# Thinning of semaphore waits in the per-slot loop (gather, square, transpose, multiply), with the tensor engine's first block peeled

A Trainium2 kernel in raw Bass, reviewed for correctness before it was run.

## The reference

~~~python
import numpy as np
import jax
import jax.numpy as jnp
def _softmax(x, axis=-1):
    return jax.nn.softmax(x, axis=axis)
def _gelu(x):
    return jax.nn.gelu(x, approximate=True)
def _silu(x):
    return jax.nn.silu(x)
def _sigmoid(x):
    return jax.nn.sigmoid(x)
def _layernorm(x, axis=-1, eps=1e-05):
    m = jnp.mean(x, axis=axis, keepdims=True)
    v = jnp.var(x, axis=axis, keepdims=True)
    return (x - m) / jnp.sqrt(v + eps)
def _scatter_add(tgt, idx, src, axis=0):
    return tgt.at[idx].add(src)
def _segment_sum(src, seg, n):
    return jax.ops.segment_sum(src, seg, n)
kernel_name = 'mk_rec_standalone_d1_rec_r8_9dac78'
def setup_inputs(seed: int=0):
    np.random.seed(seed)
    _w = jnp.asarray
    def _rec_inputs():
        import jax
        import jax.numpy as jnp
        _rk = jax.random.key(seed)
        r_cont_feats = -0.000692196 + 0.998807 * jax.random.normal(jax.random.fold_in(_rk, 1), (2048, 13), jnp.float32)
        r_cat_feats = jnp.stack([jax.random.randint(jax.random.fold_in(jax.random.fold_in(_rk, 2), 0), (2048,), 0, 99999, jnp.int32), jax.random.randint(jax.random.fold_in(jax.random.fold_in(_rk, 2), 1), (2048,), 0, 12499, jnp.int32), jax.random.randint(jax.random.fold_in(jax.random.fold_in(_rk, 2), 2), (2048,), 4, 99997, jnp.int32), jax.random.randint(jax.random.fold_in(jax.random.fold_in(_rk, 2), 3), (2048,), 2, 99997, jnp.int32), jax.random.randint(jax.random.fold_in(jax.random.fold_in(_rk, 2), 4), (2048,), 1, 99988, jnp.int32), jax.random.randint(jax.random.fold_in(jax.random.fold_in(_rk, 2), 5), (2048,), 1, 99996, jnp.int32), jax.random.randint(jax.random.fold_in(jax.random.fold_in(_rk, 2), 6), (2048,), 12, 99997, jnp.int32), jax.random.randint(jax.random.fold_in(jax.random.fold_in(_rk, 2), 7), (2048,), 17, 99995, jnp.int32), jax.random.randint(jax.random.fold_in(jax.random.fold_in(_rk, 2), 8), (2048,), 0, 99998, jnp.int32), jax.random.randint(jax.random.fold_in(jax.random.fold_in(_rk, 2), 9), (2048,), 0, 99998, jnp.int32), jax.random.randint(jax.random.fold_in(jax.random.fold_in(_rk, 2), 10), (2048,), 3, 99993, jnp.int32), jax.random.randint(jax.random.fold_in(jax.random.fold_in(_rk, 2), 11), (2048,), 0, 99993, jnp.int32), jax.random.randint(jax.random.fold_in(jax.random.fold_in(_rk, 2), 12), (2048,), 1, 99988, jnp.int32), jax.random.randint(jax.random.fold_in(jax.random.fold_in(_rk, 2), 13), (2048,), 0, 99997, jnp.int32), jax.random.randint(jax.random.fold_in(jax.random.fold_in(_rk, 2), 14), (2048,), 3, 99993, jnp.int32), jax.random.randint(jax.random.fold_in(jax.random.fold_in(_rk, 2), 15), (2048,), 10, 99994, jnp.int32), jax.random.randint(jax.random.fold_in(jax.random.fold_in(_rk, 2), 16), (2048,), 10, 99998, jnp.int32), jax.random.randint(jax.random.fold_in(jax.random.fold_in(_rk, 2), 17), (2048,), 18, 99979, jnp.int32), jax.random.randint(jax.random.fold_in(jax.random.fold_in(_rk, 2), 18), (2048,), 1, 99996, jnp.int32), jax.random.randint(jax.random.fold_in(jax.random.fold_in(_rk, 2), 19), (2048,), 6, 99987, jnp.int32), jax.random.randint(jax.random.fold_in(jax.random.fold_in(_rk, 2), 20), (2048,), 6, 12500, jnp.int32), jax.random.randint(jax.random.fold_in(jax.random.fold_in(_rk, 2), 21), (2048,), 2, 12500, jnp.int32), jax.random.randint(jax.random.fold_in(jax.random.fold_in(_rk, 2), 22), (2048,), 7, 12498, jnp.int32), jax.random.randint(jax.random.fold_in(jax.random.fold_in(_rk, 2), 23), (2048,), 2, 99999, jnp.int32), jax.random.randint(jax.random.fold_in(jax.random.fold_in(_rk, 2), 24), (2048,), 29, 99990, jnp.int32), jax.random.randint(jax.random.fold_in(jax.random.fold_in(_rk, 2), 25), (2048,), 10, 99986, jnp.int32)], axis=1)
        return (r_cont_feats, r_cat_feats)
    r_cont_feats, r_cat_feats = _rec_inputs()
    def _L0_rec_setup():
        import jax, jax.numpy as jnp
        import numpy as np
        B, F_CAT, F_CONT, V, D = (2048, 26, 13, 12500, 64)
        H1, H2 = (1024, 512)
        IN_DIM = (F_CAT + F_CONT) * D
        BN_EPS = 1e-05
        def _batchnorm(x, g, b):
            mu = jnp.mean(x, axis=0)
            var = jnp.mean((x - mu) ** 2, axis=0)
            return g * (x - mu) * jax.lax.rsqrt(var + BN_EPS) + b
        key = jax.random.key(seed)
        ks = jax.random.split(key, 20)
        s = 0.05
        return {'cat_feats': jax.random.randint(ks[0], (B, F_CAT), 0, V), 'cont_feats': jax.random.normal(ks[1], (B, F_CONT), jnp.float32), 'bias': jax.random.normal(ks[2], (1,), jnp.float32), 'cat_t1': jax.random.normal(ks[3], (F_CAT, V), jnp.float32) * s, 'cat_t2': jax.random.normal(ks[4], (F_CAT, V, D), jnp.float32) * s, 'cont_t1': jax.random.normal(ks[5], (F_CONT,), jnp.float32) * s, 'cont_t2': jax.random.normal(ks[6], (F_CONT, D), jnp.float32) * s, 'W1': jax.random.normal(ks[7], (IN_DIM, H1), jnp.float32) * (1.0 / np.sqrt(IN_DIM)), 'b1': jnp.zeros((H1,), jnp.float32), 'g1': jnp.ones((H1,), jnp.float32), 'be1': jnp.zeros((H1,), jnp.float32), 'W2': jax.random.normal(ks[8], (H1, H2), jnp.float32) * (1.0 / np.sqrt(H1)), 'b2': jnp.zeros((H2,), jnp.float32), 'g2': jnp.ones((H2,), jnp.float32), 'be2': jnp.zeros((H2,), jnp.float32), 'W3': jax.random.normal(ks[9], (H2, 1), jnp.float32) * (1.0 / np.sqrt(H2)), 'b3': jnp.zeros((1,), jnp.float32)}
    _L0_rec_all = _L0_rec_setup()
    _L0_rec_in = {k: v for k, v in _L0_rec_all.items() if k in ('bias', 'cat_t1', 'cat_t2', 'cont_t1', 'cont_t2', 'W1', 'b1', 'g1', 'be1', 'W2', 'b2', 'g2', 'be2', 'W3', 'b3')}
    del _L0_rec_all
    return {'r_cont_feats': r_cont_feats, 'r_cat_feats': r_cat_feats, 'L0_rec_bias': _L0_rec_in['bias'], 'L0_rec_cat_t1': _L0_rec_in['cat_t1'], 'L0_rec_cat_t2': _L0_rec_in['cat_t2'], 'L0_rec_cont_t1': _L0_rec_in['cont_t1'], 'L0_rec_cont_t2': _L0_rec_in['cont_t2'], 'L0_rec_W1': _L0_rec_in['W1'], 'L0_rec_b1': _L0_rec_in['b1'], 'L0_rec_g1': _L0_rec_in['g1'], 'L0_rec_be1': _L0_rec_in['be1'], 'L0_rec_W2': _L0_rec_in['W2'], 'L0_rec_b2': _L0_rec_in['b2'], 'L0_rec_g2': _L0_rec_in['g2'], 'L0_rec_be2': _L0_rec_in['be2'], 'L0_rec_W3': _L0_rec_in['W3'], 'L0_rec_b3': _L0_rec_in['b3']}
def reference(r_cont_feats, r_cat_feats, L0_rec_bias, L0_rec_cat_t1, L0_rec_cat_t2, L0_rec_cont_t1, L0_rec_cont_t2, L0_rec_W1, L0_rec_b1, L0_rec_g1, L0_rec_be1, L0_rec_W2, L0_rec_b2, L0_rec_g2, L0_rec_be2, L0_rec_W3, L0_rec_b3):
    import jax
    import jax.numpy as jnp
    def _L0_rec_ref(cat_feats, cont_feats, bias, cat_t1, cat_t2, cont_t1, cont_t2, W1, b1, g1, be1, W2, b2, g2, be2, W3, b3):
        import jax, jax.numpy as jnp
        import numpy as np
        B, F_CAT, F_CONT, V, D = (2048, 26, 13, 12500, 64)
        H1, H2 = (1024, 512)
        IN_DIM = (F_CAT + F_CONT) * D
        BN_EPS = 1e-05
        def _batchnorm(x, g, b):
            mu = jnp.mean(x, axis=0)
            var = jnp.mean((x - mu) ** 2, axis=0)
            return g * (x - mu) * jax.lax.rsqrt(var + BN_EPS) + b
        fidx = jnp.arange(F_CAT)[None, :]
        first_cat = cat_t1[fidx, cat_feats]
        first_cont = cont_t1[None, :] * cont_feats
        fm_first = jnp.sum(first_cat, axis=1) + jnp.sum(first_cont, axis=1)
        emb_cat = cat_t2[fidx, cat_feats]
        emb_cont = cont_t2[None, :, :] * cont_feats[:, :, None]
        E = jnp.concatenate([emb_cat, emb_cont], axis=1)
        s = jnp.sum(E, axis=1)
        fm_second = 0.5 * jnp.sum(s * s - jnp.sum(E * E, axis=1), axis=1)
        deep = E.reshape(E.shape[0], -1)
        h = jax.nn.relu(_batchnorm(deep @ W1 + b1, g1, be1))
        h = jax.nn.relu(_batchnorm(h @ W2 + b2, g2, be2))
        deep_out = (h @ W3 + b3)[:, 0]
        out_pos = jax.nn.sigmoid(bias + fm_first + fm_second + deep_out)[:, None]
        return jnp.concatenate([1.0 - out_pos, out_pos], axis=1)
    y = _L0_rec_ref(r_cat_feats, r_cont_feats, L0_rec_bias, L0_rec_cat_t1, L0_rec_cat_t2, L0_rec_cont_t1, L0_rec_cont_t2, L0_rec_W1, L0_rec_b1, L0_rec_g1, L0_rec_be1, L0_rec_W2, L0_rec_b2, L0_rec_g2, L0_rec_be2, L0_rec_W3, L0_rec_b3)
    return y
_drawn_inputs = setup_inputs
def setup_inputs(seed=0):
    import zlib
    import numpy as np
    out = dict(_drawn_inputs(seed))
    spreads = {'L0_rec_b1': (0.0, 0.8),
     'L0_rec_g1': (1.0, 0.558),
     'L0_rec_be1': (0.0, 0.729),
     'L0_rec_b2': (0.0, 0.8),
     'L0_rec_g2': (1.0, 0.6),
     'L0_rec_be2': (0.0, 0.8)}
    factors = {}
    for name, (base, spread) in spreads.items():
        noise = np.random.default_rng([zlib.crc32(name.encode()), seed]).standard_normal(out[name].shape)
        drawn = base * np.exp(spread * noise) if base else spread * noise
        out[name] = jnp.asarray(drawn.astype(out[name].dtype))
    for name, factor in factors.items():
        out[name] = (out[name] * factor).astype(out[name].dtype)
    return out
~~~

## The kernel before

This version passed the check below.

~~~python
from contextlib import ExitStack
import concourse.bass as bass
from concourse import mybir
BATCH, CAT, CONT, VOCAB, DIM = 2048, 26, 13, 12500, 64
H1, H2 = 1024, 512
P = 128
EPS = 1e-5
TILES = BATCH // P
BT = 2
BLOCKS = TILES // BT
BC = BT * P
KT = CAT // 2
ROW = DIM + 1
PAIR = 2 * ROW
C1 = H1 // P
C2 = H2 // P
ACC_BANKS = C1 * BC // 512
TP = 3
CONT_KT = -(-CONT // 2)
NB2 = 512
LEAD = 2
ONE_AHEAD, CAUGHT_UP = 3, 7
AHEAD = 3
AHEAD_FIRST = 5
WARM_PRODUCTS = 11
BETWEEN = 2
ADDED_BY_PE = 1
N2 = BATCH // NB2
EMPTY = 1
NORM_PARTS = [(0, 1), (1, 2), (2, 4), (4, 6), (6, 8)]
FM_STEPS = 7
ADDED_EARLY = 8
PAR = 2 * C1 + 4 * C2 + 2
CROWS = CONT + 1
def build(nc, table, cat, cont_t, cont_tab, cont_diag, w1, w2, b1_row, params, out):
    f32, f32r = mybir.dt.float32, mybir.dt.float32r
    i32, bf16 = mybir.dt.int32, mybir.dt.bfloat16
    ACT, ALU, AX = mybir.ActivationFunctionType, mybir.AluOpType, mybir.AxisListType
    ds = bass.ds
    base = -(-nc.sbuf_base // 32) * 32
    cursor = [base]
    def place(name, shape, dtype, size=4):
        n = size
        for d in shape[1:]:
            n *= d
        t = nc.alloc_sbuf_tensor_at(name, shape, dtype, offset=cursor[0])
        cursor[0] += -(-n // 32) * 32
        assert cursor[0] <= nc.sbuf_usable_end, (name, cursor[0])
        return t
    w1_at = cursor[0]
    w1_sb = place("w1_sb", [P, KT, H1], f32)
    h1 = place("h1", [P, C1, BATCH], f32)
    emb = place("emb", [P, BT, KT * PAIR], f32)
    x_sb = place("x_sb", [P, KT, BC], f32)
    w2raw = place("w2raw", [P, C1, H2], f32)
    w2hi = place("w2hi", [P, C1, H2], f32r)
    w2lo = place("w2lo", [P, C1, H2], f32r)
    m_sb = place("m_sb", [CROWS, H1], f32)
    cont_sb = place("cont_sb", [CROWS, BC], f32)
    cont_sq = place("cont_sq", [CONT, BC], f32)
    ctab = place("ctab", [CONT, ROW], f32)
    ctab_sq = place("ctab_sq", [CONT, DIM], f32)
    cnorm = place("cnorm", [CONT, 1], f32)
    diag = place("diag", [P, CONT_KT * CONT], f32)
    idx_all = place("idx_all", [P, (TILES + BT) * CAT], i32)
    idx_off = place("idx_off", [P, CAT], i32)
    idx_now = place("idx_now", [P, BT, CAT], i32)
    ident = place("ident", [P, P], f32)
    par = place("par", [P, PAR], f32)
    junk = place("junk", [P, P], bf16, 2)
    misc_sb = place("misc_sb", [P, BT, ROW + 1], f32)
    last_tot = place("last_tot", [P, BT, PAIR], f32)
    last_add = place("last_add", [P, BT, PAIR], f32)
    ssum = place("ssum", [P, BT, DIM], f32)
    ssum_sq = place("ssum_sq", [P, BT, DIM], f32)
    lin0 = place("lin0", [P, BT], f32)
    lin1 = place("lin1", [P, BT], f32)
    lin = place("lin", [P, TILES], f32)
    ssq = place("ssq", [P, TILES], f32)
    esq = place("esq", [P, TILES, KT], f32)
    eps = place("eps", [P, 1], f32)
    warm = place("warm", [P, 1], f32)
    stats1 = place("stats1", [P, C1, BLOCKS, 6], f32)
    mv1 = place("mv1", [P, C1, 2], f32)
    bn1 = place("bn1", [P, 5, C1], f32)
    kt_bytes = H1 * 4
    hhi = nc.alloc_sbuf_tensor_at("hhi", [P, C1, NB2], f32r, offset=w1_at)
    hlo = nc.alloc_sbuf_tensor_at("hlo", [P, C1, NB2], f32r, offset=w1_at + 4 * kt_bytes)
    hfull = nc.alloc_sbuf_tensor_at("hfull", [P, 2, NB2], f32, offset=w1_at + 8 * kt_bytes)
    cursor[0] = w1_at + 9 * kt_bytes
    esq_sum = place("esq_sum", [P, TILES], f32)
    fm_a = place("fm_a", [P, TILES], f32)
    fm_b = place("fm_b", [P, TILES], f32)
    fm = place("fm", [P, TILES], f32)
    stats2 = place("stats2", [P, C2, N2, 6], f32)
    mv2 = place("mv2", [P, C2, 2], f32)
    bn2 = place("bn2", [P, 5, C2], f32)
    prob = place("prob", [P, TILES, 2], f32)
    ones = place("ones", [P, 1], f32)
    out_shift = place("out_shift", [P, 1], f32)
    raw = h1[:, :, :].rearrange("p c (s n) -> p (c s) n", n=H1)
    STD, RSTD, SCALE, MEAN_SCALE, SHIFT = range(5)
    g1, be1 = (par[:, i * C1:(i + 1) * C1] for i in range(2))
    b2, g2, be2, w3 = (par[:, 2 * C1 + i * C2:2 * C1 + (i + 1) * C2] for i in range(4))
    bias_col, b3_col = par[:, PAR - 2:PAR - 1], par[:, PAR - 1:PAR]
    with ExitStack() as ctx:
        bank = [ctx.enter_context(nc.psum_tensor(f"bank{i}", [P, 512], f32)) for i in range(8)]
        acc = [bank[c * BC // 512][:, c * BC % 512:c * BC % 512 + BC] for c in range(C1)]
        tp = [bank[ACC_BANKS + i][:, 0:BC] for i in range(TP)]
        z = bank[4][:, 0:TILES]
        misc = bank[ACC_BANKS][:, BC:BC + BT * 128].rearrange("p (j c) -> p j c", j=BT)
        tot = bank[ACC_BANKS + TP][:, 0:BT * PAIR].rearrange("p (j c) -> p j c", j=BT)
        def sem(name):
            return ctx.enter_context(nc.semaphore(name))
        idx_first, idx_in, par_in, diag_in, ctab_in = sem("idx_first"), sem("idx_in"), sem("par_in"), sem("diag_in"), sem("ctab_in")
        b1_in, cont_ones = sem("b1_in"), sem("cont_ones")
        wc_in = [sem(f"wc_in{j}") for j in range(CONT_KT)]
        w1_in = [sem(f"w1_in{k}") for k in range(KT)]
        cont_in = sem("cont_in")
        off_made, ident_zero, ident_made = sem("off_made"), sem("ident_zero"), sem("ident_made")
        idx_step = sem("idx_step")
        idx_ready = sem("idx_ready")
        gathered = [sem(f"gathered{k}") for k in range(KT)]
        slot_open = sem("slot_open")
        m_done, m_ready = sem("m_done"), sem("m_ready")
        cnorm_ready, cont_sq_ready, cont_used = sem("cnorm_ready"), sem("cont_sq_ready"), sem("cont_used")
        transposed, x_ready = sem("transposed"), sem("x_ready")
        acc_full = sem("acc_full")
        acc_free = [sem(f"acc_free{m}") for m in range(ACC_BANKS)]
        squared, summed = sem("squared"), sem("summed")
        misc_full, misc_read = sem("misc_full"), sem("misc_read")
        fm_step = sem("fm_step")
        stats1_done, mean1_ready = sem("stats1_done"), sem("mean1_ready")
        std1_ready, norm1_ready = sem("std1_ready"), sem("norm1_ready")
        norm_step = sem("norm_step")
        eps_ready = sem("eps_ready")
        w2_in, w2hi_ready, w2_ready = sem("w2_in"), sem("w2hi_ready"), sem("w2_ready")
        h_high, h_full, h_split = sem("h_high"), sem("h_full"), sem("h_split")
        h_used = [sem(f"h_used{k}") for k in range(C1 - 1)]
        acc2_full, acc2_free = sem("acc2_full"), sem("acc2_free")
        stats2_done, mean2_ready = sem("stats2_done"), sem("mean2_ready")
        std2_ready, norm2_ready = sem("std2_ready"), sem("norm2_ready")
        fin_step = sem("fin_step")
        out2_ready, u_ready = sem("out2_ready"), sem("u_ready")
        ones_ready, shift_ready = sem("ones_ready"), sem("shift_ready")
        fm_ready, z_done, prob_ready, neg_ready = (
            sem("fm_ready"), sem("z_done"), sem("prob_ready"), sem("neg_ready"))
        out_done = sem("out_done")
        def x_done(b, k):
            return b * KT + (k + 1 + TP)
        def tp_free(b, k):
            if k >= TP:
                return x_done(b, k - TP)
            return b * KT + (k if k else TP)
        def bank2(n, m):
            return bank[(n + 1) % 2 * C2 + m][:, :]
        W2_AT = {k: k - LEAD for k in range(LEAD, C1 + LEAD)}
        NEXT_AT = {1: 0, 3: 1}
        block = ctx.enter_context(nc.Block())
        @block.sync
        def _(sp):
            first = BT * CAT
            sp.dma_start(idx_all[:, 0:first], cat[:, 0:first]).then_inc(idx_first, 16)
            sp.dma_start(idx_all[:, first:TILES * CAT], cat[:, first:]).then_inc(idx_in, 16)
            rows = w1[CAT * DIM:, :]
            for j in range(CONT_KT):
                held = min(P, CONT * DIM - j * P)
                sp.dma_start(raw[0:held, j, :], rows[j * P:j * P + held, :]).then_inc(wc_in[j], 16)
            sp.wait_ge(cont_ones, 1)
            sp.dma_start(cont_sb[0:CONT, :], cont_t[:, 0:BC]).then_inc(cont_in, 16)
            for k in range(KT):
                sp.dma_start(w1_sb[:, k, :], w1[k * P:(k + 1) * P, :]).then_inc(w1_in[k], 16)
            with sp.Fori(1, BLOCKS) as b:
                sp.wait_ge(cont_used, b + EMPTY)
                sp.dma_start(cont_sb[0:CONT, :], cont_t[:, ds(b * BC, BC)]).then_inc(cont_in, 16)
            for k in range(C1):
                sp.dma_start(w2raw[:, k, :], w2[k * P:(k + 1) * P, :]).then_inc(w2_in, 16)
            sp.wait_ge(neg_ready, 1)
            sp.wait_ge(prob_ready, 1)
            sp.dma_start(out, prob[:, :, :].rearrange("p t c -> p (t c)")).then_inc(out_done, 16)
            sp.wait_ge(out_done, 16)
        @block.gpsimd
        def _(pool):
            nc.gpsimd.iota(idx_off[:, :], pattern=[[VOCAB, CAT]], base=0,
                           channel_multiplier=0).then_inc(off_made, 1)
            nc.gpsimd.memset(ident[:, :], 1.0).then_inc(ident_zero, 1)
            pool.wait_ge(ident_zero, 1)
            nc.gpsimd.affine_select(out=ident[:, :], in_=ident[:, :], compare_op=ALU.is_equal, fill=0.0,
                                    base=0, pattern=[[-1, P]], channel_multiplier=1).then_inc(ident_made, 1)
            def gather(b, ahead):
                for k in range(KT):
                    pool.wait_ge(transposed, b * KT + (KT + k + 1 - ahead))
                    pool.wait_ge(idx_ready, b * KT + (k + 1))
                    pool.wait_ge(summed, b * KT + (k + 1))
                    pool.wait_ge(squared, b * (BT * KT) + BT * (k + 1))
                    pool.sem_inc(slot_open, 1)
                    for j in range(BT):
                        for half in range(2):
                            at = k * PAIR + half * ROW
                            f = 2 * k + half
                            nc.gpsimd.indirect_dma_start(
                                out=emb[:, j, at:at + ROW], out_offset=None, in_=table,
                                in_offset=bass.IndirectOffsetOnAxis(ap=idx_now[:, j, f:f + 1], axis=0),
                            ).then_inc(gathered[k], 16)
            gather(0, AHEAD_FIRST)
            with pool.Fori(1, BLOCKS) as b:
                gather(b, AHEAD)
        @block.scalar
        def _(act):
            act.dma_start(diag[:, :], cont_diag).then_inc(diag_in, 16)
            act.dma_start(ctab[:, :], cont_tab).then_inc(ctab_in, 16)
            act.dma_start(par[:, :], params).then_inc(par_in, 16)
            act.dma_start(m_sb[CONT:CROWS, :], b1_row).then_inc(b1_in, 16)
            for free in acc_free:
                act.sem_inc(free, EMPTY)
            act.sem_inc(squared, BT * KT)
            act.sem_inc(x_ready, TP)
            act.wait_ge(ctab_in, 16)
            nc.scalar.activation(ctab_sq[:, :], ctab[:, 0:DIM], ACT.Square,
                                 accum_out=cnorm[:, :]).then_inc(cnorm_ready, 1)
            act.wait_ge(m_done, 1)
            for half in range(2):
                nc.scalar.activation(m_sb[0:CONT, half * 512:(half + 1) * 512], bank[half][0:CONT, :],
                                     ACT.Copy).then_inc(m_ready, 1)
            act.wait_ge(par_in, 16)
            def x_copy(b, k):
                act.wait_ge(transposed, (b + 1) * KT + (k + 1))
                nc.scalar.activation(x_sb[:, k, :], tp[k % TP], ACT.Copy).then_inc(x_ready, 1)
            def square(b, k):
                act.wait_ge(gathered[k], 16 * 2 * BT * (b + 1))
                for j in range(BT):
                    act.wait_ge(squared, (b + 1) * (BT * KT) + (BT * k + j))
                    nc.scalar.activation(junk[:, :], emb[:, j, k * PAIR + 1:k * PAIR + 1 + P], ACT.Square,
                                         accum_out=esq[:, ds(b * BT + j, 1), k]).then_inc(squared, 1)
            def sums_out(b, m):
                act.wait_ge(acc_full, b * ACC_BANKS + (m + 1 + EMPTY))
                nc.scalar.activation(h1[:, 2 * m:2 * m + 2, ds(b * BC, BC)],
                                     bank[m][:, :].rearrange("p (c n) -> p c n", n=BC),
                                     ACT.Copy).then_inc(acc_free[m], 1)
            def last_sums_out(m):
                act.wait_ge(stats1_done, C1 * (BLOCKS - 1) + 2 * m + 2)
                sums_out(BLOCKS - 1, m)
            def cont_squares(b):
                act.wait_ge(cont_in, 16 * (b + 1))
                nc.scalar.activation(cont_sq[:, :], cont_sb[0:CONT, :], ACT.Square).then_inc(cont_sq_ready, 1)
            cont_squares(0)
            for k in range(LEAD):
                square(0, k)
                x_copy(0, k)
            with act.Fori(0, BLOCKS - 1) as b:
                for k in range(LEAD, KT):
                    square(b, k)
                    x_copy(b, k)
                    if k == KT // 2:
                        cont_squares(b + 1)
                for m in range(ACC_BANKS):
                    sums_out(b, m)
                    if m in NEXT_AT:
                        square(b + 1, NEXT_AT[m])
                        x_copy(b + 1, NEXT_AT[m])
            b = BLOCKS - 1
            for k in range(LEAD, KT):
                x_copy(b, k)
                if k < ADDED_EARLY:
                    square(b, k)
                if k in W2_AT:
                    i = W2_AT[k]
                    act.wait_ge(w2_in, 16 * C1)
                    nc.scalar.activation(w2hi[:, i, :], w2raw[:, i, :], ACT.Copy).then_inc(w2hi_ready, 1)
            act.wait_ge(eps_ready, 1)
            nc.scalar.activation(warm[:, :], eps[:, :], ACT.Sqrt)
            def std(bn, mv, lo, hi, mean_ready, std_ready):
                act.wait_ge(mean_ready, hi)
                nc.scalar.activation(bn[:, STD, lo:hi], mv[:, lo:hi, 1], ACT.Sqrt,
                                     bias=eps[:, :]).then_inc(std_ready, 1)
            def std1(part_no):
                std(bn1, mv1, *NORM_PARTS[part_no], mean1_ready, std1_ready)
            def hidden_high(n, k):
                src = h1[:, k, n * NB2:(n + 1) * NB2]
                if n >= 1:
                    if k < C1 - 1:
                        act.wait_ge(h_used[k], n)
                    else:
                        act.wait_ge(acc2_full, n * C2)
                nc.scalar.activation(hhi[:, k, :], src, ACT.Relu, bias=bn1[:, SHIFT, k:k + 1],
                                     scale=bn1[:, SCALE, k:k + 1]).then_inc(h_high, 1)
            def hidden_full(n, k):
                i = n * C1 + k
                if i >= 2:
                    act.wait_ge(h_split, i - 1)
                nc.scalar.activation(hfull[:, i % 2, :], h1[:, k, n * NB2:(n + 1) * NB2], ACT.Relu,
                                     bias=bn1[:, SHIFT, k:k + 1],
                                     scale=bn1[:, SCALE, k:k + 1]).then_inc(h_full, 1)
            def sums2_out(n, m):
                act.wait_ge(stats2_done, n * C2 + m + 1)
                nc.scalar.activation(h1[:, m, n * NB2:(n + 1) * NB2], bank2(n, m), ACT.Identity,
                                     bias=b2[:, m:m + 1]).then_inc(acc2_free, 1)
            std1(0)
            act.wait_ge(norm1_ready, 1)
            hidden_high(0, 0)
            std1(1)
            hidden_full(0, 0)
            act.wait_ge(norm1_ready, 2)
            hidden_high(0, 1)
            hidden_full(0, 1)
            std1(2)
            last_sums_out(0)
            act.wait_ge(norm1_ready, 3)
            hidden_high(0, 2)
            hidden_full(0, 2)
            last_sums_out(1)
            std1(3)
            hidden_high(0, 3)
            hidden_full(0, 3)
            act.wait_ge(norm1_ready, 4)
            hidden_high(0, 4)
            hidden_full(0, 4)
            std1(4)
            last_sums_out(2)
            hidden_high(0, 5)
            hidden_full(0, 5)
            last_sums_out(3)
            act.wait_ge(norm1_ready, 5)
            for k in range(6, C1):
                hidden_high(0, k)
                hidden_full(0, k)
            for k in range(ADDED_EARLY, KT):
                square(b, k)
            for n in range(1, N2):
                for k in range(C1):
                    hidden_high(n, k)
                    hidden_full(n, k)
                for m in range(C2):
                    sums2_out(n - 1, m)
            def out2(m, n):
                act.wait_ge(acc2_free, (N2 - 1) * C2 + (m + 1 if n == N2 - 1 else 0))
                x = h1[:, m, n * NB2:(n + 1) * NB2]
                nc.scalar.activation(x, x, ACT.Relu, bias=bn2[:, SHIFT, m:m + 1],
                                     scale=bn2[:, SCALE, m:m + 1]).then_inc(out2_ready, 1)
            for m in range(C2 - 1):
                std(bn2, mv2, m, m + 1, mean2_ready, std2_ready)
                sums2_out(N2 - 1, m)
                act.wait_ge(norm2_ready, m + 1)
                for n in range(N2):
                    out2(m, n)
            m = C2 - 1
            std(bn2, mv2, m, m + 1, mean2_ready, std2_ready)
            act.wait_ge(norm2_ready, m + 1)
            for n in range(N2 - 1):
                out2(m, n)
            act.wait_ge(shift_ready, 1)
            nc.scalar.activation(h1[:, m, (N2 - 1) * NB2:], bank2(N2 - 1, m), ACT.Relu, bias=out_shift[:, :],
                                 scale=bn2[:, SCALE, m:m + 1]).then_inc(out2_ready, 1)
            nc.scalar.activation(warm[:, :], eps[:, :], ACT.Sigmoid)
            act.wait_ge(z_done, 1)
            nc.scalar.activation(prob[:, :, 1], z, ACT.Sigmoid).then_inc(prob_ready, 1)
        @block.vector
        def _(dve):
            for free in (misc_read, fm_step):
                dve.sem_inc(free, EMPTY)
            dve.sem_inc(summed, KT)
            nc.vector.memset(eps[:, :], EPS).then_inc(eps_ready, 1)
            nc.vector.memset(idx_all[:, TILES * CAT:], 0)
            nc.vector.memset(cont_sb[:, :], 1.0).then_inc(cont_ones, 1)
            count = [0]
            def counted(ins):
                count[0] += 1
                ins.then_inc(idx_step, 1)
                dve.wait_ge(idx_step, count[0])
            SCRATCH_KT = 4
            def find_rows(t0, t1):
                cols = slice(t0 * CAT, t1 * CAT)
                x = idx_all[:, cols]
                w = emb[:, 1, SCRATCH_KT * PAIR:][:, cols]
                counted(nc.vector.tensor_scalar(w, x, 0, VOCAB, ALU.is_lt, ALU.mult))
                counted(nc.vector.tensor_tensor(w, w, x, ALU.add))
                counted(nc.vector.tensor_scalar(w, w, 0, VOCAB - 1, ALU.max, ALU.min))
                dve.wait_ge(off_made, 1)
                counted(nc.vector.tensor_tensor(x.rearrange("p (t f) -> p t f", f=CAT),
                                                w.rearrange("p (t f) -> p t f", f=CAT),
                                                idx_off[:, :].unsqueeze(1).to_broadcast([P, t1 - t0, CAT]),
                                                ALU.add))
            def stage_indices(k, first_tile):
                src = idx_all[:, :].rearrange("p (t f) -> p t f", f=CAT)
                nc.vector.tensor_copy(idx_now[:, :, 2 * k:2 * k + 2],
                                      src[:, ds(first_tile, BT), 2 * k:2 * k + 2]).then_inc(idx_ready, 1)
            dve.wait_ge(idx_first, 16)
            find_rows(0, BT)
            for k in range(SCRATCH_KT):
                stage_indices(k, 0)
            dve.wait_ge(idx_in, 16)
            find_rows(BT, TILES)
            for k in range(SCRATCH_KT, KT):
                stage_indices(k, 0)
            def add_up(b, k):
                rows = emb[:, :, k * PAIR:(k + 1) * PAIR]
                dve.wait_ge(gathered[k], 16 * 2 * BT * (b + 1))
                if k == 0:
                    nc.vector.tensor_copy(tot, rows).then_inc(summed, 1)
                else:
                    dve.wait_ge(summed, (b + 1) * KT + k)
                    nc.vector.tensor_tensor(tot, rows, tot, ALU.add).then_inc(summed, 1)
            def keep_misc(b):
                dve.wait_ge(misc_full, b + 1)
                dve.wait_ge(x_ready, x_done(b, 0))
                nc.vector.tensor_copy(misc_sb[:, :, :], misc[:, :, 0:ROW + 1]).then_inc(misc_read, 1)
            def fm_terms(b, tot):
                def done_steps(n):
                    dve.wait_ge(fm_step, FM_STEPS * b + (n + EMPTY))
                dve.wait_ge(misc_read, b + (1 + EMPTY))
                nc.vector.tensor_tensor(ssum[:, :, :], tot[:, :, 1:1 + DIM], misc_sb[:, :, 0:DIM],
                                        ALU.add).then_inc(fm_step, 1)
                nc.vector.tensor_tensor(lin0[:, :], tot[:, :, 0], misc_sb[:, :, DIM],
                                        ALU.add).then_inc(fm_step, 1)
                done_steps(2)
                nc.vector.tensor_tensor(ssum[:, :, :], tot[:, :, 1 + DIM:1 + P], ssum[:, :, :],
                                        ALU.add).then_inc(fm_step, 1)
                nc.vector.tensor_tensor(lin1[:, :], tot[:, :, PAIR - 1], lin0[:, :], ALU.add).then_inc(fm_step, 1)
                done_steps(4)
                nc.vector.tensor_tensor(ssum_sq[:, :, :], ssum[:, :, :], ssum[:, :, :],
                                        ALU.mult).then_inc(fm_step, 1)
                nc.vector.scalar_tensor_tensor(out=lin[:, ds(b * BT, BT)], in0=misc_sb[:, :, DIM + 1],
                                               scalar=-0.5, in1=lin1[:, :], op0=ALU.mult,
                                               op1=ALU.add).then_inc(fm_step, 1)
                done_steps(6)
                nc.vector.tensor_reduce(ssq[:, ds(b * BT, BT)], ssum_sq[:, :, :], AX.X,
                                        ALU.add).then_inc(fm_step, 1)
            def stats(b, m):
                dve.wait_ge(acc_free[m], b + (1 + EMPTY))
                for c in (2 * m, 2 * m + 1):
                    nc.vector.bn_stats(stats1[:, c, ds(b, 1), :].rearrange("p b s -> p (b s)"),
                                       h1[:, c, ds(b * BC, BC)]).then_inc(stats1_done, 1)
            def start_block(b, k):
                add_up(b, k)
                stage_indices(k, (b + 1) * BT)
                if k == 0:
                    keep_misc(b)
            for k in range(LEAD):
                start_block(0, k)
            with dve.Fori(0, BLOCKS - 1) as b:
                for k in range(LEAD, KT):
                    add_up(b, k)
                    stage_indices(k, (b + 1) * BT)
                dve.wait_ge(summed, (b + 2) * KT)
                fm_terms(b, tot)
                for m in range(ACC_BANKS):
                    stats(b, m)
                    if m in NEXT_AT:
                        start_block(b + 1, NEXT_AT[m])
            b = BLOCKS - 1
            for k in range(LEAD, KT):
                if k < ADDED_EARLY:
                    add_up(b, k)
                if k == ADDED_EARLY - 1:
                    dve.wait_ge(summed, (b + 1) * KT + ADDED_EARLY)
                    nc.vector.tensor_copy(last_tot[:, :, :], tot).then_inc(summed, 1)
                if k in W2_AT:
                    i = W2_AT[k]
                    dve.wait_ge(w2hi_ready, i + 1)
                    nc.vector.tensor_tensor(w2lo[:, i, :], w2raw[:, i, :], w2hi[:, i, :].bitcast(f32),
                                            ALU.subtract).then_inc(w2_ready, 1)
            steps = [0]
            def chained(ins):
                steps[0] += 1
                ins.then_inc(norm_step, 1)
                dve.wait_ge(norm_step, steps[0])
            def norm(bn, mv, bias, g, be, lo, hi, std_ready, part_no, norm_ready):
                dve.wait_ge(std_ready, part_no + 1)
                chained(nc.vector.reciprocal(bn[:, RSTD, lo:hi], bn[:, STD, lo:hi]))
                chained(nc.vector.tensor_tensor(bn[:, SCALE, lo:hi], g[:, lo:hi], bn[:, RSTD, lo:hi], ALU.mult))
                if bias is None:
                    chained(nc.vector.tensor_tensor(bn[:, MEAN_SCALE, lo:hi], mv[:, lo:hi, 0],
                                                    bn[:, SCALE, lo:hi], ALU.mult))
                else:
                    chained(nc.vector.scalar_tensor_tensor(
                        out=bn[:, MEAN_SCALE, lo:hi], in0=mv[:, lo:hi, 0], scalar=bias[:, lo:hi],
                        in1=bn[:, SCALE, lo:hi], op0=ALU.add, op1=ALU.mult))
                nc.vector.tensor_tensor(bn[:, SHIFT, lo:hi], be[:, lo:hi], bn[:, MEAN_SCALE, lo:hi],
                                        ALU.subtract).then_inc(norm_ready, 1)
            def last_stats(c):
                dve.wait_ge(acc_full, b * ACC_BANKS + (c // 2 + 1 + EMPTY))
                nc.vector.bn_stats(stats1[:, c, b, :], acc[c]).then_inc(stats1_done, 1)
            def mean1(c):
                dve.wait_ge(stats1_done, C1 * b + c + 1)
                nc.vector.bn_aggr(mv1[:, c, :],
                                  stats1[:, c, :, :].rearrange("p b s -> p (b s)")).then_inc(mean1_ready, 1)
            def norm1(part_no):
                lo, hi = NORM_PARTS[part_no]
                dve.wait_ge(mean1_ready, hi)
                norm(bn1, mv1, None, g1, be1, lo, hi, std1_ready, part_no, norm1_ready)
            def h_low(n, k):
                i = n * C1 + k
                dve.wait_ge(h_full, i + 1)
                nc.vector.tensor_tensor(hlo[:, k, :], hfull[:, i % 2, :], hhi[:, k, :].bitcast(f32),
                                        ALU.subtract).then_inc(h_split, 1)
            def statistics2(n, m):
                dve.wait_ge(acc2_full, n * C2 + m + 1)
                nc.vector.bn_stats(stats2[:, m, n, :], bank2(n, m)).then_inc(stats2_done, 1)
            last_stats(0)
            mean1(0)
            last_stats(1)
            norm1(0)
            mean1(1)
            last_stats(2)
            last_stats(3)
            norm1(1)
            mean1(2)
            mean1(3)
            h_low(0, 0)
            h_low(0, 1)
            norm1(2)
            last_stats(4)
            last_stats(5)
            mean1(4)
            mean1(5)
            h_low(0, 2)
            last_stats(6)
            last_stats(7)
            mean1(6)
            mean1(7)
            norm1(3)
            h_low(0, 3)
            norm1(4)
            for k in range(4, C1):
                h_low(0, k)
            nc.vector.memset(ones[:, :], 1.0).then_inc(ones_ready, 1)
            rows = emb[:, :, :].rearrange("p j (k c) -> p j c k", c=PAIR)[:, :, :, ADDED_EARLY:KT]
            chained(nc.vector.tensor_reduce(last_add[:, :, :], rows, AX.X, ALU.add))
            chained(nc.vector.tensor_tensor(last_tot[:, :, :], last_tot[:, :, :], last_add[:, :, :], ALU.add))
            fm_terms(b, last_tot)
            dve.wait_ge(fm_step, FM_STEPS * BLOCKS + EMPTY)
            dve.wait_ge(squared, (BLOCKS + 1) * BT * KT)
            chained(nc.vector.tensor_reduce(esq_sum[:, :], esq[:, :, :], AX.X, ALU.add))
            chained(nc.vector.tensor_tensor(fm_a[:, :], ssq[:, :], esq_sum[:, :], ALU.subtract))
            chained(nc.vector.scalar_tensor_tensor(out=fm_b[:, :], in0=fm_a[:, :], scalar=0.5, in1=lin[:, :],
                                                   op0=ALU.mult, op1=ALU.add))
            nc.vector.tensor_scalar(fm[:, :], fm_b[:, :], bias_col, b3_col, ALU.add, ALU.add).then_inc(fm_ready, 1)
            for n in range(1, N2):
                for k in range(C1):
                    h_low(n, k)
                for m in range(C2):
                    statistics2(n - 1, m)
            def weighted(m, n):
                dve.wait_ge(out2_ready, m * N2 + n + 1)
                cols = slice(n * NB2, (n + 1) * NB2)
                u, x, w = h1[:, 0, cols], h1[:, m, cols], w3[:, m:m + 1]
                if m == 0:
                    nc.vector.tensor_scalar(u, x, w, None, ALU.mult).then_inc(u_ready, 1)
                else:
                    dve.wait_ge(u_ready, (m - 1) * N2 + n + 1)
                    nc.vector.scalar_tensor_tensor(out=u, in0=x, scalar=w, in1=u, op0=ALU.mult,
                                                   op1=ALU.add).then_inc(u_ready, 1)
            def mean2(m):
                dve.wait_ge(stats2_done, (N2 - 1) * C2 + m + 1)
                nc.vector.bn_aggr(mv2[:, m, :],
                                  stats2[:, m, :, :].rearrange("p n s -> p (n s)")).then_inc(mean2_ready, 1)
                dve.wait_ge(mean2_ready, m + 1)
            for m in range(C2):
                statistics2(N2 - 1, m)
                mean2(m)
                if m == C2 - 1:
                    weighted(m - 1, N2 - 1)
                norm(bn2, mv2, b2, g2, be2, m, m + 1, std2_ready, m, norm2_ready)
                if m < C2 - 1:
                    for n in range(N2 - (m == C2 - 2)):
                        weighted(m, n)
            dve.wait_ge(norm2_ready, C2)
            scale, shift = bn2[:, SCALE, m:m + 1], bn2[:, SHIFT, m:m + 1]
            nc.vector.scalar_tensor_tensor(out=out_shift[:, :], in0=scale, scalar=b2[:, m:m + 1], in1=shift,
                                           op0=ALU.mult, op1=ALU.add).then_inc(shift_ready, 1)
            for n in range(ADDED_BY_PE, N2):
                weighted(m, n)
            dve.wait_ge(prob_ready, 1)
            nc.vector.tensor_scalar(prob[:, :, 0], prob[:, :, 1], -1.0, 1.0, ALU.mult, ALU.add).then_inc(neg_ready, 1)
        @block.tensor
        def _(pe):
            for free in (cont_used, acc_full):
                pe.sem_inc(free, EMPTY)
            pe.sem_inc(transposed, KT)
            pe.wait_ge(diag_in, 16)
            for j in range(CONT_KT):
                pe.wait_ge(wc_in[j], 16)
                rows = P if 2 * j + 1 < CONT else DIM
                for half in range(2):
                    done = nc.tensor.matmul(bank[half][0:CONT, :], diag[0:rows, j * CONT:(j + 1) * CONT],
                                            raw[0:rows, j, half * 512:(half + 1) * 512],
                                            start=(j == 0), stop=(j == CONT_KT - 1))
            done.then_inc(m_done, 1)
            pe.wait_ge(ident_made, 1)
            pe.wait_ge(ctab_in, 16)
            pe.wait_ge(cnorm_ready, 1)
            pe.wait_ge(m_ready, 2)
            pe.wait_ge(b1_in, 16)
            def transpose(b, k):
                s = k % TP
                if k == TP:
                    pe.wait_ge(misc_read, b + (1 + EMPTY))
                pe.wait_ge(gathered[k], 16 * 2 * BT * (b + 1))
                pe.wait_ge(x_ready, tp_free(b, k))
                for j in range(BT):
                    done = nc.tensor.transpose(tp[s][:, j * P:(j + 1) * P],
                                               emb[:, j, k * PAIR + 1:k * PAIR + 1 + P], ident[:, :])
                done.then_inc(transposed, 1)
            def x_wait(b, k):
                pe.wait_ge(x_ready, x_done(b, k))
                pe.wait_ge(w1_in[k], 16)
            def product(k, c, stop=False):
                return nc.tensor.matmul(acc[c], w1_sb[:, k, c * P:(c + 1) * P], x_sb[:, k, :], start=False,
                                        stop=stop, skip_group_check=True)
            def multiply(b, k):
                x_wait(b, k)
                for c in range(C1):
                    done = product(k, c, k == KT - 1)
                    if k == KT - 1 and c % 2:
                        done.then_inc(acc_full, 1)
            def finish(b):
                for k in range(KT - LEAD, KT):
                    x_wait(b, k)
                for m in range(ACC_BANKS):
                    for k in range(KT - LEAD, KT):
                        for c in (2 * m, 2 * m + 1):
                            done = product(k, c, k == KT - 1)
                    done.then_inc(acc_full, 1)
                    if m in NEXT_AT:
                        if NEXT_AT[m] == 0:
                            misc_products(b + 1)
                        transpose(b + 1, NEXT_AT[m])
            def misc_products(b):
                pe.wait_ge(cont_in, 16 * (b + 1))
                pe.wait_ge(x_ready, tp_free(b, 0))
                pe.wait_ge(cont_sq_ready, b + 1)
                for j in range(BT):
                    cols = slice(j * P, (j + 1) * P)
                    nc.tensor.matmul(misc[:, j, 0:ROW], cont_sb[0:CONT, cols], ctab[:, :], start=True, stop=True)
                    done = nc.tensor.matmul(misc[:, j, ROW:ROW + 1], cont_sq[:, cols], cnorm[:, :],
                                            start=True, stop=True)
                done.then_inc(misc_full, 1)
            def continuous(b):
                for c in range(C1):
                    if c % 2 == 0:
                        pe.wait_ge(acc_free[c // 2], b + EMPTY)
                    done = nc.tensor.matmul(acc[c], m_sb[:, c * P:(c + 1) * P], cont_sb[:, :],
                                            start=(c % 2 == 0), stop=False, skip_group_check=True)
                done.then_inc(cont_used, 1)
            misc_products(0)
            for k in range(LEAD):
                transpose(0, k)
            with pe.Fori(0, BLOCKS - 1) as b:
                continuous(b)
                for k in range(LEAD, KT):
                    transpose(b, k)
                    multiply(b, k - LEAD)
                finish(b)
            b = BLOCKS - 1
            continuous(b)
            done = 0
            for k in range(LEAD, KT):
                transpose(b, k)
                behind = LEAD if k < ONE_AHEAD else 1 if k < CAUGHT_UP else 0
                for i in range(done, k + 1 - behind):
                    multiply(b, i)
                done = k + 1 - behind
            terms = ((w2hi, hhi), (w2lo, hhi), (w2hi, hlo))
            def products(n, k, m, which):
                cols = slice(m * P, (m + 1) * P)
                for i in which:
                    w, x = terms[i]
                    done = nc.tensor.matmul(bank2(n, m), w[:, k, cols], x[:, k, :],
                                            start=(k == 0 and i == 0), stop=(k == C1 - 1 and i == 2))
                if k == C1 - 1 and i == 2:
                    done.then_inc(acc2_full, 1)
                return done
            pe.wait_ge(summed, BLOCKS * KT + ADDED_EARLY + 1)
            for n in range(N2 - 1):
                if n == 1:
                    for m in range(ACC_BANKS):
                        pe.wait_ge(acc_free[m], BLOCKS + EMPTY)
                if n >= 2:
                    pe.wait_ge(acc2_free, (n - 1) * C2)
                for k in range(C1):
                    pe.wait_ge(h_high, n * C1 + k + 1)
                    pe.wait_ge(w2_ready, k + 1)
                    for m in range(C2):
                        products(n, k, m, (0, 1))
                    pe.wait_ge(h_split, n * C1 + k + 1)
                    for m in range(C2):
                        done = products(n, k, m, (2,))
                    if k < C1 - 1:
                        done.then_inc(h_used[k], 1)
            n = N2 - 1
            pe.wait_ge(acc2_free, (n - 1) * C2)
            for m in range(C2):
                for k in range(C1):
                    if m == 0:
                        pe.wait_ge(h_split, n * C1 + k + 1)
                    products(n, k, m, (0, 1, 2))
            def z_parts(m, n, w, stop=False):
                for t in range(n * NB2 // P, (n + 1) * NB2 // P):
                    done = nc.tensor.matmul(z[:, t:t + 1], h1[:, m, t * P:(t + 1) * P], w, start=False, stop=stop,
                                            skip_group_check=True)
                return done
            pe.wait_ge(acc2_free, (N2 - 1) * C2)
            pe.wait_ge(ones_ready, 1)
            pe.wait_ge(fm_ready, 1)
            nc.tensor.matmul(z, ident[:, :], fm[:, :], start=True, stop=False, skip_group_check=True)
            for n in range(ADDED_BY_PE):
                pe.wait_ge(u_ready, (C2 - 2) * N2 + n + 1)
                z_parts(0, n, ones[:, :])
            def keep_warm(times):
                for _ in range(times):
                    nc.tensor.matmul(bank[C2 + 1][:, :], w2hi[:, 0, 0:P], hhi[:, 0, :], start=True, stop=True)
            keep_warm(WARM_PRODUCTS)
            m = C2 - 1
            for n in range(ADDED_BY_PE):
                pe.wait_ge(out2_ready, m * N2 + n + 1)
                z_parts(m, n, w3[:, m:m + 1], True)
                keep_warm(BETWEEN)
            for n in range(ADDED_BY_PE, N2):
                pe.wait_ge(u_ready, m * N2 + n + 1 - ADDED_BY_PE)
                done = z_parts(0, n, ones[:, :], True)
            done.then_inc(z_done, 1)
def kernel(**inputs):
    import numpy as np
    import concourse.bacc as bacc
    from concourse.bass_utils import run_bass_kernel_spmd
    x = {k.replace("L0_rec_", ""): np.asarray(v) for k, v in inputs.items()}
    table = np.empty((CAT, VOCAB, ROW), np.float32)
    table[0::2, :, 0], table[0::2, :, 1:] = x["cat_t1"][0::2], x["cat_t2"][0::2]
    table[1::2, :, DIM], table[1::2, :, :DIM] = x["cat_t1"][1::2], x["cat_t2"][1::2]
    cat = np.ascontiguousarray(x["r_cat_feats"].reshape(P, TILES * CAT))
    cont_t = np.ascontiguousarray(x["r_cont_feats"].reshape(P, TILES, CONT).transpose(2, 1, 0).reshape(CONT, BATCH))
    cont_tab = np.concatenate([x["cont_t2"], x["cont_t1"][:, None]], axis=1)
    cont_diag = np.zeros((P, CONT_KT, CONT), np.float32)
    for f in range(CONT):
        cont_diag[(f % 2) * DIM:(f % 2 + 1) * DIM, f // 2, f] = x["cont_t2"][f]
    cols = [x[n].reshape(-1, P).T for n in ("g1", "be1", "b2", "g2", "be2", "W3")]
    cols += [np.broadcast_to(x[n].reshape(1, 1), (P, 1)) for n in ("bias", "b3")]
    arrays = {
        "table": table.reshape(CAT * VOCAB, ROW), "cat": cat, "cont_t": cont_t, "cont_tab": cont_tab,
        "cont_diag": cont_diag.reshape(P, CONT_KT * CONT), "w1": x["W1"], "w2": x["W2"],
        "b1_row": x["b1"].reshape(1, H1),
        "params": np.concatenate(cols, axis=1),
    }
    arrays = {f"in_{k}": np.ascontiguousarray(v) for k, v in arrays.items()}
    nc = bacc.Bacc("TRN2", target_bir_lowering=False, num_devices=1)
    args = [nc.dram_tensor(k, v.shape, mybir.dt.from_np(v.dtype), kind="ExternalInput").ap()
            for k, v in arrays.items()]
    out = nc.dram_tensor("out", (BATCH, 2), mybir.dt.float32, kind="ExternalOutput").ap()
    build(nc, *args, out.rearrange("(p t) c -> p (t c)", p=P))
    r = run_bass_kernel_spmd(nc, [arrays], core_ids=[0])
    return r.results[0]["out"]
~~~

## The change

The per-slot loop of the embedding pipeline carries waits whose ordering other waits and in-order engine queues already give. The change drops the `summed` and `squared` waits from the gather, the self-wait between squares, and the `tp_free` wait from the transposes and the continuous-feature products. The W1 arrival wait is needed only once, so the tensor engine's block 0 is peeled and alone waits on `w1_in`. The aim is fewer sequencer instructions per slot with the same data flow.

~~~diff
--- before.py
+++ after.py
@@ -147,12 +147,8 @@
             sem("fm_ready"), sem("z_done"), sem("prob_ready"), sem("neg_ready"))
         out_done = sem("out_done")
         def x_done(b, k):
             return b * KT + (k + 1 + TP)
-        def tp_free(b, k):
-            if k >= TP:
-                return x_done(b, k - TP)
-            return b * KT + (k if k else TP)
         def bank2(n, m):
             return bank[(n + 1) % 2 * C2 + m][:, :]
         W2_AT = {k: k - LEAD for k in range(LEAD, C1 + LEAD)}
         NEXT_AT = {1: 0, 3: 1}
@@ -190,10 +186,8 @@
             def gather(b, ahead):
                 for k in range(KT):
                     pool.wait_ge(transposed, b * KT + (KT + k + 1 - ahead))
                     pool.wait_ge(idx_ready, b * KT + (k + 1))
-                    pool.wait_ge(summed, b * KT + (k + 1))
-                    pool.wait_ge(squared, b * (BT * KT) + BT * (k + 1))
                     pool.sem_inc(slot_open, 1)
                     for j in range(BT):
                         for half in range(2):
                             at = k * PAIR + half * ROW
@@ -228,9 +222,8 @@
                 nc.scalar.activation(x_sb[:, k, :], tp[k % TP], ACT.Copy).then_inc(x_ready, 1)
             def square(b, k):
                 act.wait_ge(gathered[k], 16 * 2 * BT * (b + 1))
                 for j in range(BT):
-                    act.wait_ge(squared, (b + 1) * (BT * KT) + (BT * k + j))
                     nc.scalar.activation(junk[:, :], emb[:, j, k * PAIR + 1:k * PAIR + 1 + P], ACT.Square,
                                          accum_out=esq[:, ds(b * BT + j, 1), k]).then_inc(squared, 1)
             def sums_out(b, m):
                 act.wait_ge(acc_full, b * ACC_BANKS + (m + 1 + EMPTY))
@@ -595,28 +588,30 @@
                 s = k % TP
                 if k == TP:
                     pe.wait_ge(misc_read, b + (1 + EMPTY))
                 pe.wait_ge(gathered[k], 16 * 2 * BT * (b + 1))
-                pe.wait_ge(x_ready, tp_free(b, k))
                 for j in range(BT):
                     done = nc.tensor.transpose(tp[s][:, j * P:(j + 1) * P],
                                                emb[:, j, k * PAIR + 1:k * PAIR + 1 + P], ident[:, :])
                 done.then_inc(transposed, 1)
             def x_wait(b, k):
                 pe.wait_ge(x_ready, x_done(b, k))
-                pe.wait_ge(w1_in[k], 16)
             def product(k, c, stop=False):
                 return nc.tensor.matmul(acc[c], w1_sb[:, k, c * P:(c + 1) * P], x_sb[:, k, :], start=False,
                                         stop=stop, skip_group_check=True)
-            def multiply(b, k):
+            def multiply(b, k, first=False):
                 x_wait(b, k)
+                if first:
+                    pe.wait_ge(w1_in[k], 16)
                 for c in range(C1):
                     done = product(k, c, k == KT - 1)
                     if k == KT - 1 and c % 2:
                         done.then_inc(acc_full, 1)
-            def finish(b):
+            def finish(b, first):
                 for k in range(KT - LEAD, KT):
                     x_wait(b, k)
+                    if first:
+                        pe.wait_ge(w1_in[k], 16)
                 for m in range(ACC_BANKS):
                     for k in range(KT - LEAD, KT):
                         for c in (2 * m, 2 * m + 1):
                             done = product(k, c, k == KT - 1)
@@ -626,9 +621,8 @@
                             misc_products(b + 1)
                         transpose(b + 1, NEXT_AT[m])
             def misc_products(b):
                 pe.wait_ge(cont_in, 16 * (b + 1))
-                pe.wait_ge(x_ready, tp_free(b, 0))
                 pe.wait_ge(cont_sq_ready, b + 1)
                 for j in range(BT):
                     cols = slice(j * P, (j + 1) * P)
                     nc.tensor.matmul(misc[:, j, 0:ROW], cont_sb[0:CONT, cols], ctab[:, :], start=True, stop=True)
@@ -644,14 +638,17 @@
                 done.then_inc(cont_used, 1)
             misc_products(0)
             for k in range(LEAD):
                 transpose(0, k)
-            with pe.Fori(0, BLOCKS - 1) as b:
+            def whole_block(b, first=False):
                 continuous(b)
                 for k in range(LEAD, KT):
                     transpose(b, k)
-                    multiply(b, k - LEAD)
-                finish(b)
+                    multiply(b, k - LEAD, first)
+                finish(b, first)
+            whole_block(0, True)
+            with pe.Fori(1, BLOCKS - 1) as b:
+                whole_block(b)
             b = BLOCKS - 1
             continuous(b)
             done = 0
             for k in range(LEAD, KT):
~~~

## The check

The check is the build for the chip, then a run in the instruction-level simulator with its race detector on. The run must end, and the outputs must be finite and agree with the reference within bounds. The ways it can end:

A. it passes
B. a data race: two accesses to the same memory (SBUF, PSUM or DRAM) that nothing orders, a PSUM bank conflict among them
C. a semaphore race: a wait that different increments can meet, or an increment or clear that is not ordered with a wait and can change what the wait sees
D. deadlock or hang: instructions wait on each other for ever, whether the build finds the cycle, the simulator stops, or the run times out
E. NaN or inf turns up in an output or on the way
F. wrong values: finite, but they differ from the reference by more than the check allows
G. a read of memory that was never written or still holds another tile's data, or an access out of bounds
H. the build refuses the kernel: no space, an operand or instruction that the hardware rules do not allow, or a check of the builder such as low-precision accumulation
I. the chip stops the program with an error

## The review, before the run

**Square scratch, least trusted.** Each `square` writes `junk[:, :]`, and the removed line `act.wait_ge(squared, (b + 1) * (BT * KT) + (BT * k + j))` made each one wait for the one before.
- Nothing else orders j=0 against j=1: they are consecutive ScalarE instructions.
- It is a pure write-after-write on one in-order engine. Nobody reads `junk`, and each `accum_out` has its own `esq` column.
- The Trainium skill's PSUM page calls the ScalarE queue strict FIFO. Its VectorE page reports stale data for same-engine read-after-write only.
- The edit keeps the self-wait on `summed` in `add_up`, which is a true read-after-write.
- If the detector demands a semaphore even for same-engine write-after-write, it fires at `square(0, 0)`. No ScalarE or VectorE pair in the old code settles this; `keep_warm` overwrites one bank unsynchronised, but on TensorE.

**emb slot k, gather(b,k) against readers of block b-1.**
- VectorE: `add_up(b-1,k)` precedes `stage_indices(k, b*BT)` in program order. Thirteen initial stagings plus (b-1)*13+k+1 give exactly the awaited `b * KT + (k + 1)`. That later VectorE completions cover earlier ones is already relied on: the `idx_all` padding memset has no increment of its own.
- TensorE: the `transposed` wait reaches transpose(b,k-3), or (b-1,k+10) for k<3. Both come after transpose(b-1,k).
- ScalarE, k≥3: transpose(b,k-3) follows the `x_wait(b-1,12)` in `finish`. `x_copy(b-1,12)` follows every square of that block.
- ScalarE, k<3: before transpose(b-1,10) TensorE has passed `x_wait(b-1,7)`, so squares 0 to 7 are done and 0 to 2 are enough.
- Block 0: the removed waits were met by the initial increments. The index scratch in slots from 4 up is still guarded by `idx_ready`. No gather follows the last block, so its late squares are safe.

**Transpose banks without `tp_free`.** transpose(b,k) needs `x_copy(b,k-3)` finished.
- Main loop: `multiply(b,k-3)` ran just before and waited for it.
- k=0,1,2 reuse the slots of k=12,10,11 of the previous block. `finish` waits for x_done of 11 and 12 before any of them.
- Last block: before k=3, `multiply(b,0)` has run. From k=4 the multiplies are further ahead.
- `misc` shares bank 4 with `tp[0]`. `misc_products(b+1)` runs after x_done(b,12). The `misc_read` wait at k==TP and the `x_ready` wait in `keep_misc` are unchanged, so no bank collision appears.

**W1.** `multiply(0,k,True)` waits for slots 0 to 10 and `finish(0,True)` for 11 and 12. Later blocks inherit that through TensorE program order.

**Peeled loop.**
- Block 0 is a Python call and `Fori(1, BLOCKS - 1)` runs 1 to 6. The tail runs 7, so there are eight blocks as before.
- `finish` is called only from `whole_block`. `tp_free` has no caller left.
- Plain-integer waits are already used in the tail.

**Counts.**
- `squared`: 26 + 208 = 234 = (BLOCKS+1)*BT*KT.
- `summed`: 13 + 91 + 8 + 1 = 113, the value TensorE awaits.
- `x_ready` still starts at TP, matching `x_done`.
- `gathered[k]` gains 64 per block. The next block's four DMAs cannot start before all three readers have passed their wait, so no wait is met by the wrong increments.

**Deadlock.** No new kind of wait is added, and no increment is removed.

**Numerics, shapes, uninitialised reads.** Arithmetic, layouts and addresses are untouched.

The only removed wait that others do not imply is the one for `junk`. In-order ScalarE execution should cover it, so a pass is somewhat more likely than a reported race.

A 59%, B 36%, C 2%, D 1%, E 0%, F 1%, G 0%, H 1%, I 0%.
Forecast: A.

## The result

The version failed with a data race.

~~~text
RaceCondition: Single-core race (core 0)
WRITE(junk_68) without proper synchronization with prior op WRITE(junk_68) which is Activation instruction #9, but this WRITE is only synchronized with Activation instructions through #0.
Prior Instruction I-623 : ACT Activation wait:S[gathered0]>=64 out=[dt.bfloat16@junk_68_set:[[128, 128], [1, 128]], dt.float32@esq_78_set:[[208, 128], [13, 1]]] in=[dt.float32@emb_51_set+1:[[3380, 128], [1, 128]], 0, 1, 0] func=ActivationFunctionType.Square  update:S[squared]++1
Current Instruction I-624 : ACT Activation out=[dt.bfloat16@junk_68_set:[[128, 128], [1, 128]], dt.float32@esq_78_set+13:[[208, 128], [13, 1]]] in=[dt.float32@emb_51_set+1691:[[3380, 128], [1, 128]], 0, 1, 0] func=ActivationFunctionType.Square  update:S[squared]++1
~~~

## Why

**The fault.** The fault is the deletion of `act.wait_ge(squared, (b + 1) * (BT * KT) + (BT * k + j))` from `square`. Every `square` activation writes its elementwise result to the same tile, `junk[:, :]`. After the deletion the only wait left in the function is `act.wait_ge(gathered[k], 16 * 2 * BT * (b + 1))`, which stands above the loop over `j`. The activations for j=0 and j=1 are therefore consecutive ScalarE instructions that write the same bytes with no semaphore between them.

**The message matched to the code.** The prior instruction waits for `S[gathered0]>=64`, which is `16 * 2 * BT` with b=0 and k=0. It reads `emb` at element 1 and accumulates at the start of `esq`. The current instruction carries no wait. It reads `emb` at 1691, which is KT*PAIR + 1 = 1690 + 1, and accumulates at +13, which is one tile further at KT = 13. The pair is `square(0, 0)` with j=0 and j=1.

The tool says that the second write "is only synchronized with Activation instructions through #0". None of the waits ScalarE has passed by then brings back the completion of one of its own recent instructions. The deleted wait did that. At b=0, k=0, j=1 it asked for 27: the initial 26 from `act.sem_inc(squared, BT * KT)` plus the one increment of the j=0 activation.

**What the check demands.** The detector does not accept in-order issue on ScalarE as ordering between two writes of one SBUF tile. The same fault recurs in every call of `square`, because nothing stands between its two activations.

**Repair.** No repaired version is shown. The smallest one is to put the deleted wait back inside the `j` loop of `square` (not run). The `squared` increments and their initial value are unchanged, so the old numbers still fit: 26 plus 26 per block, taken in the order k, then j. In the last block the squares for k of 8 and above come later, but still in that order. A second `junk` tile would only move the race to the next reuse, unless a wait covers that reuse.

With respect to the result, the restored line satisfies the checker rather than correcting a value. `junk` is read nowhere, and each activation has its own `esq` column.

**Lines not involved in this message.** These are the removed `summed` and `squared` waits in `gather`, the removed `tp_free` waits, the moved `w1_in` wait and the peeled block 0. None of them touches `junk`.

**What stays open.** The run stopped at the first race, so the other removals were not confirmed. The review's count derives an order for each from remaining waits. The `emb` argument for ScalarE needs a later `x_copy` increment to cover the earlier squares. The phrase "through #0" suggests that the detector tracks such prefixes, but no run above shows the changed kernel passing with only the `square` wait restored.

## On a chip

Probably only the checker objects to this pair: `junk` is never read, and the two activations put their sums in different `esq` columns, so the order of the two `junk` writes changes no result. This rests on the code, and on the Trainium skill's PSUM page, which calls the ScalarE queue strict FIFO; no chip run is shown.

## The review in hindsight

The review named the cause and chose another letter. It put the square scratch first, saw that "Nothing else orders j=0 against j=1", and even named `square(0, 0)` as the place where a detector would fire. It gave B 36% and forecast A.

The step that went wrong is "In-order ScalarE execution should cover it". That is an argument about queue order on the chip, while the check is a race detector with rules of its own. A skill page that reports stale data for read-after-write says nothing on whether the detector accepts an unordered write-after-write; that silence was taken as permission.

The review also wrote that no ScalarE or VectorE pair in the old code settles this. The deleted line itself was evidence. In the passing version ScalarE waited on its own `squared` count before every square. `emb` is only read there, the `esq` columns differ, and `junk` is the only memory that two squares both write. The one counterexample offered, `keep_warm`, is on TensorE and writes PSUM, so it does not carry over to ScalarE and SBUF.

The other removals were each matched with a remaining wait by numbers. This was the only one without a substitute, which should have outweighed a chip-side argument.

## What to carry to other kernels

When a change deletes semaphore waits, name for each one the remaining wait that implies it; if the only substitute is program order on the same engine, the race detector may object. It did here for write-after-write on a scratch output that nobody reads: two consecutive ScalarE activations into one SBUF tile were reported, while the unsynchronised overwrites of `keep_warm` on TensorE passed in the old version. A self-wait with no visible reader to protect may exist for such a tile, so look up every output of the instruction, the discarded one included, before removing it.
